# A change to a kernel

A Trainium2 kernel in raw Bass. Each change is traced through the code before it is run; then its result is given, and at the end why.

## The inputs

From the reference program:

~~~python
kernel_name = 'mk_seq_preln_d1_jaxref_r8_72a439'
_drawn_inputs = setup_inputs
def setup_inputs(seed: int=0):
    np.random.seed(seed)
    _w = jnp.asarray
    def _L0_attn_setup():
        import jax, jax.numpy as jnp
        import numpy as np
        B, N, D = (4, 512, 128)
        H, F = (16, 128)
        HD = D // H
        key = jax.random.key(seed)
        k1, k2, k3, k4, k5 = jax.random.split(key, 5)
        x = jax.random.normal(k1, (B, N, D), dtype=jnp.float32)
        W_qkv = jax.random.normal(k2, (3 * D, D), dtype=jnp.float32) * np.sqrt(2.0 / D)
        proj = jax.random.normal(k3, (H, HD, F), dtype=jnp.float32) / np.sqrt(HD)
        W_out = jax.random.normal(k4, (D, D), dtype=jnp.float32) * np.sqrt(2.0 / D)
        b_out = jnp.zeros((D,), dtype=jnp.float32)
        return {'x': x, 'W_qkv': W_qkv, 'proj': proj, 'W_out': W_out, 'b_out': b_out}
    _L0_attn_in = _L0_attn_setup()
    def _L0_ffn_setup():
        import jax, jax.numpy as jnp
        import numpy as np
        EMBED_DIM = 128
        HIDDEN_DIM = 512
        NUM_EXPERTS = 8
        TOP_K = 2
        key = jax.random.key(seed)
        ks = jax.random.split(key, 4)
        std1 = float(np.sqrt(2.0 / EMBED_DIM))
        std2 = float(np.sqrt(2.0 / HIDDEN_DIM))
        x = jax.random.normal(ks[0], (1, 256, EMBED_DIM), dtype=jnp.float32)
        w_router = jax.random.normal(ks[1], (EMBED_DIM, NUM_EXPERTS), dtype=jnp.float32) * 0.02
        w1 = jax.random.normal(ks[2], (NUM_EXPERTS, EMBED_DIM, HIDDEN_DIM), dtype=jnp.float32) * std1
        b1 = jnp.zeros((NUM_EXPERTS, HIDDEN_DIM), dtype=jnp.float32)
        w2 = jax.random.normal(ks[3], (NUM_EXPERTS, HIDDEN_DIM, EMBED_DIM), dtype=jnp.float32) * std2
        b2 = jnp.zeros((NUM_EXPERTS, EMBED_DIM), dtype=jnp.float32)
        return {'x': x, 'w_router': w_router, 'w1': w1, 'b1': b1, 'w2': w2, 'b2': b2}
    _L0_ffn_in = _L0_ffn_setup()
    _d = {'L0_attn_x': _L0_attn_in['x'], 'L0_attn_W_qkv': _L0_attn_in['W_qkv'], 'L0_attn_proj': _L0_attn_in['proj'], 'L0_attn_W_out': _L0_attn_in['W_out'], 'L0_attn_b_out': _L0_attn_in['b_out'], 'L0_ffn_w_router': _L0_ffn_in['w_router'], 'L0_ffn_w1': _L0_ffn_in['w1'], 'L0_ffn_b1': _L0_ffn_in['b1'], 'L0_ffn_w2': _L0_ffn_in['w2'], 'L0_ffn_b2': _L0_ffn_in['b2']}
    _x0 = _d['L0_attn_x']
    _d['L0_attn_x'] = jax.random.normal(jax.random.fold_in(jax.random.key(seed), 1), (8, 256, 128), dtype=_x0.dtype)
    del _x0
    return _d
def setup_inputs(seed=0):
    import zlib
    import numpy as np
    out = dict(_drawn_inputs(seed))
    spreads = {'L0_attn_b_out': (0.0, 0.1), 'L0_ffn_b1': (0.0, 0.377), 'L0_ffn_b2': (0.0, 0.378)}
    factors = {}
    for name, (base, spread) in spreads.items():
        noise = np.random.default_rng([zlib.crc32(name.encode()), seed]).standard_normal(out[name].shape)
        drawn = base * np.exp(spread * noise) if base else spread * noise
        out[name] = jnp.asarray(drawn.astype(out[name].dtype))
    for name, factor in factors.items():
        out[name] = (out[name] * factor).astype(out[name].dtype)
    return out
~~~

## The kernel

This version passes the check below. Parts that the changes do not touch are left out, as marked.

~~~python
import math
from contextlib import ExitStack
import concourse.bass as bass
from concourse import mybir
F32 = mybir.dt.float32
F32R = mybir.dt.float32r
BF16 = mybir.dt.bfloat16
U32 = mybir.dt.uint32
I32 = mybir.dt.int32
ALU = mybir.AluOpType
ACT = mybir.ActivationFunctionType
AX = mybir.AxisListType
P = 128
D = 128
B, N = 8, 256
T = B * N // P
TPB = N // P
H, HD, F = 16, 8, 128
G = 4
HG = H // G
# ... lines 21 to 23 left out
FR = 8
SLOT = 16
CH = 4
TC = T // CH
# ... lines 28 to 33 left out
NR = T // RT
ROW = 130
BT = 256
CAP = T * P + BT
NB = 23
TRASH = E * CAP
XG_ROWS = TRASH + BT
FAR = 1 << 20
XS = 6
# ... lines 43 to 55 stand in the diff
        def ps(name, shape):
            return ctx.enter_context(nc.psum_tensor(name, shape, F32))
        def sem(name):
            return ctx.enter_context(nc.semaphore(name))
        ident_s = sb("ident_s", [P, P])
        wqkvT_s = sb("wqkvT_s", [D, 3 * D])
# ... lines 62 to 65 left out
        w_raw = sb("w_raw", [P, 2, 2, HID])
        w1 = sb("w1", [P, E, 2, HID], F32R)
        w2 = sb("w2", [P, E, C, 2, D], F32R)
        b1_s = sb("b1_s", [P, E, C])
        b2_s = sb("b2_s", [E, D])
        upper_s = sb("upper_s", [P, P])
# ... lines 72 to 78 stand in the diff
        x_all = sb("x_all", [P, T, D])
        stats = sb("stats", [P, T, 6])
        mv = sb("mv", [P, T, 2])
        rstd = sb("rstd", [P, T])
        qk_hi = sb("qk_hi", [D, 2, T * P], F32R)
        qk_lo = sb("qk_lo", [D, 2, T * P], F32R)
        v_all = sb("v_all", [P, T, D])
        v_z = sb("v_z", [P, 2, TPB, H, 2 * SLOT])
        stack = sb("stack", [P, 2, G, 2, N], F32R)
        exps = sb("exps", [P, RING, 512])
        feats = sb("feats", [P, FR, 512])
# ... lines 90 to 92 left out
        rden = sb("rden", [P, TPB * H])
        attn = sb("attn", [P, TPB, D])
        attnT = sb("attnT", [D, N])
        stats2 = sb("stats2", [P, TPB, 6])
        mv2 = sb("mv2", [P, TPB, 2])
        rstd2 = sb("rstd2", [P, TPB])
        xn2 = sb("xn2", [P, 2, 2, RT, ROW])
        xn2T = sb("xn2T", [D, 2, N])
        lmax = sb("lmax", [P, T])
        ls = sb("ls", [P, T, E])
        lexp = sb("lexp", [P, T, E])
        lsum = sb("lsum", [P, T])
        top8 = sb("top8", [P, T, 8])
        etop = sb("etop", [P, T, 2])
        topi = sb("topi", [P, T, 8], U32)
        topf = sb("topf", [P, T, 2])
        chosen = sb("chosen", [P, T, 2, E])
        mask = sb("mask", [P, T, E], BF16)
# ... lines 111 to 114 left out
        posf = sb("posf", [P, T, 2])
        posu = sb("posu", [P, T, 2], U32)
        nblk = sb("nblk", [P, E])
        upto = sb("upto", [P, E])
        eblk = sb("eblk", [P, NB])
        first = sb("first", [P, NB])
# ... lines 121 to 126 stand in the diff
        proj_raw = feats[0:KS - 1, 4:8, :].rearrange("p a n -> p (a n)")
        xnT = exps[:, 0:2, :]
        st_f = stack[:].bitcast(F32)
        w1_f = w1[:].bitcast(F32)
        spare = w_raw[:].rearrange("p a b n -> p (a b n)")
        taken = [0]
        def of_spare(n):
            taken[0] += n
            assert taken[0] <= 4 * HID
            return spare[:, taken[0] - n:taken[0]]
# ... lines 137 to 142 stand in the diff
        pastn = of_spare(NB * E).rearrange("p (k e) -> p k e", e=E)
        st_flat = stack[:].rearrange("p k g s n -> p (k g s n)")
        w1_slot = [st_flat[:, k * 2 * HID:(k + 1) * 2 * HID].rearrange("p (h n) -> p h n", h=2) for k in range(WS)]
        w1_slot_f = [w.bitcast(F32) for w in w1_slot]
        w2_v = w2[:].rearrange("p e c h d -> p e c (h d)")
        hi_flat = qk_hi[:].rearrange("p s n -> p (s n)")
        lo_flat = qk_lo[:].rearrange("p s n -> p (s n)")
        gel = [feats[:, 2 * k:2 * k + 2, :] for k in range(GS)]
        gel_hi = [hi_flat[:, 2 * GT * k:2 * GT * (k + 1)].rearrange("p (a n) -> p a n", n=GT) for k in range(GS)]
        gel_lo = [lo_flat[:, 2 * GT * k:2 * GT * (k + 1)].rearrange("p (a n) -> p a n", n=GT) for k in range(GS)]
        x_hi = [hi_flat[:, 2 * GT * GS + BT * k:2 * GT * GS + BT * (k + 1)] for k in range(WS)]
        x_lo = [lo_flat[:, 2 * GT * GS + BT * k:2 * GT * GS + BT * (k + 1)] for k in range(WS)]
# ... lines 155 to 160 stand in the diff
            return cv[:, CV[name][0]:CV[name][1]]
        feat_ps = ps("feat_ps", [P, RING, 512])
        kv_ps = ps("kv_ps", [P, 512])
        at_ps = ps("at_ps", [P, 512])
        mix_ps = ps("mix_ps", [P, 512])
        x_ps = ps("x_ps", [P, 512])
        y_ps = [mix_ps[:].rearrange("p (j n) -> p j n", j=2), at_ps[:].rearrange("p (j n) -> p j n", j=2)]
        logit_ps = x_ps[:, 0:T * E].rearrange("p (t e) -> p t e", e=E)
        xT_ps = [x_ps, kv_ps]
        rank_ps = x_ps[:, T * E:2 * T * E].rearrange("p (t e) -> p t e", e=E)
# ... lines 171 to 175 left out
        x_in = [sem("x_in_0"), sem("x_in_1"), sem("x_in_rest")]
# ... lines 177 to 200 left out
        kvz_sb = sem("kvz_sb")
        atT_sb = sem("atT_sb")
        atok_ps = sem("atok_ps")
        den_done = sem("den_done")
        rden_done = sem("rden_done")
        attn_done = sem("attn_done")
# ... lines 207 to 212 stand in the diff
        l2_veps = sem("l2_veps")
        l2_rstd = sem("l2_rstd")
        l2_xn = sem("l2_xn")
        xn2T_ps = sem("xn2T_ps")
        xn2T_sb = sem("xn2T_sb")
        logit_mm = sem("logit_mm")
# ... lines 219 to 227 left out
        rank_done = sem("rank_done")
        pos_done = sem("pos_done")
        gates_done = sem("gates_done")
        run_done = sem("run_done")
        dest_set = sem("dest_set")
        xn2_twice = sem("xn2_twice")
        sent = [sem("sent_first"), sem("sent_second")]
        count_mm = sem("count_mm")
        list_done = sem("list_done")
# ... lines 237 to 243 stand in the diff
        bias_mm = sem("bias_mm")
        bias_done = sem("bias_done")
        w1_in = [sem(f"w1_in_{s}") for s in range(WS)]
        xg_in = [sem(f"xg_in_{s}") for s in range(XS)]
        xT_mm = sem("xT_mm")
        xhi_done = sem("xhi_done")
# ... lines 250 to 256 left out
        ysum_done = sem("ysum_done")
        yout_done = sem("yout_done")
        y_sent = [sem(f"y_sent_{s}") for s in range(YS)]
        stack_in = [sem("stack_in_even"), sem("stack_in_odd")]
        stack_first = [sem(f"stack_first_{g}") for g in range(G)]
        def xnT_bank(c):
            return x_ps if c % 2 == 0 else kv_ps
        def tiles_of(r):
            return r * RT, (r + 1) * RT
# ... lines 266 to 277 stand in the diff
            hi_v = qk_hi[:].bitcast(F32).rearrange("p s (b n) -> p s b n", n=N)
            lo_v = qk_lo[:].bitcast(F32).rearrange("p s (b n) -> p s b n", n=N)
            def stack_batch(b):
                k = b % 2
                for g in range(G):
                    there = stack_first[g] if b == 0 else stack_in[k]
                    rows = slice(32 * g, 32 * g + 32)
                    for at, src in ((0, hi_v), (32, lo_v), (64, hi_v)):
                        sp.dma_start(st_f[at:at + 32, k, g, :, :], src[rows, :, b, :]).then_inc(there, 16)
            sp.dma_start(woT_s[:], woT).then_inc(consts_in, 16)
            sp.dma_start(bout_s[:], bout).then_inc(consts_in, 16)
            sp.dma_start(wr_s[:], wr).then_inc(consts_in, 16)
            sp.dma_start(b1_s[:], b1).then_inc(consts_in, 16)
            sp.dma_start(b2_s[:], b2).then_inc(consts_in, 16)
            sp.dma_start(upper_s[:], upper).then_inc(route_in, 16)
            sp.dma_start(cv[:], cvec).then_inc(route_in, 16)
            sp.dma_start(dest_s[:], dest).then_inc(route_in, 16)
            sp.wait_ge(fill_set, 1)
            sp.dma_start(xg[TRASH:TRASH + BT, :].rearrange("(p j) w -> p j w", j=2), fill[:]).then_inc(filled, 16)
# ... lines 297 to 300 left out
            for b in range(2, B):
# ... lines 302 to 306 left out
                sp.dma_start(w_raw[:, b % 2, :, :], wcat[b]).then_inc(w_in[b % 2], 16)
            sp.wait_ge(feat_mm, B * U)
            sp.wait_ge(ends_done, 1)
            sp.wait_ge(wlo_done, 2 * E)
            sp.wait_ge(vz_done, 2 * B)
            def w1_of(k):
                s = k % WS
                if k >= WS:
                    sp.wait_ge(hid_mm, C * (k - WS + 1))
                    sp.wait_ge(gelu_done, C * (k - WS + 1))
                e = sp.value_load(ei[0:1, k:k + 1], min_val=0, max_val=E - 1)
                sp.dma_start(w1_slot_f[s], w1_f[:, bass.ds(e, 1), :, :]).then_inc(w1_in[s], 16)
                sp.dma_start(b1_blk[:, s, :], b1_s[:, bass.ds(e, 1), :]).then_inc(w1_in[s], 16)
# ... lines 320 to 327 stand in the diff
            for e in range(E):
                row = sp.value_load(endi[0:1, e:e + 1], min_val=0, max_val=TRASH)
                sp.dma_start(xg[bass.ds(row, BT), :].rearrange("(p j) w -> p j w", j=2), fill[:]).then_inc(filled, 16)
# ... lines 331 to 353 stand in the diff
            pool.memset(fill[:], 0.0).then_inc(pool_set, 1)
            pool.wait_ge(pool_set, 2)
            pool.memset(proj_st[96:97, :].bitcast(F32), 1.0).then_inc(ones_set, 1)
            pool.wait_ge(ones_set, 1)
            pool.memset(fill[:].bitcast(U32)[:, :, D], FAR).then_inc(fill_set, 1)
            pool.wait_ge(fill_set, 1)
            for c in range(CH):
                ts = slice(c * TC, (c + 1) * TC)
                pool.wait_ge(ln_mv, TC * (c + 1))
                pool.tensor_scalar(rstd[:, ts], mv[:, ts, 1], EPS, None, ALU.add).then_inc(ln_veps, 1)
                pool.wait_ge(ln_veps, c + 1)
                pool.tensor_tensor(rstd[:, ts], rstd[:, ts], half_neg[:], ALU.pow).then_inc(ln_rstd, 1)
# ... lines 366 to 375 left out
            v_src = v_all[:].rearrange("p (b j) (s l h d) -> p b l (j s) h d", j=TPB, s=2, l=2, h=HG)
# ... lines 377 to 383 left out
            def norm_of(b):
                pool.wait_ge(l2_mv, 2 * b + 2)
                pool.tensor_scalar(rstd2[:], mv2[:, :, 1], EPS, None, ALU.add).then_inc(l2_veps, 1)
                pool.wait_ge(l2_veps, b + 1)
                pool.tensor_tensor(rstd2[:], rstd2[:], half_neg[:, 0:TPB], ALU.pow).then_inc(l2_rstd, 1)
                pool.wait_ge(l2_rstd, b + 1)
                k, at = b // 2 % 2, TPB * (b % 2)
                if b >= 4:
                    pool.wait_ge(xn2T_ps, b - 3)
                    pool.wait_ge(xn2_twice, b - 3)
                    for c in range(2):
                        pool.wait_ge(sent[c], 16 * RT * (b // 2 - 1))
                for j in range(TPB):
# ... lines 397 to 405 stand in the diff
                                   ALU.subtract).then_inc(wlo_done, 1)
                pool.tensor_tensor(w2[:, e, :, 1, :], w_raw[:, e % 2, 1, :].rearrange("p (c d) -> p c d", d=D),
                                   w2[:, e, :, 0, :].bitcast(F32), ALU.subtract).then_inc(wlo_done, 1)
            def send(r, c):
                t0, t1 = tiles_of(r)
                pool.wait_ge(gates_done, r + 1)
                pool.wait_ge(pos_done, r + 1)
                pool.wait_ge(dest_set, 4 * (r + 1))
                if c:
                    pool.wait_ge(xn2_twice, 2 * (r + 1))
                else:
                    pool.wait_ge(l2_xn, t1)
                for t in range(t0, t1):
                    pool.indirect_dma_start(out=xg, out_offset=bass.IndirectOffsetOnAxis(posu[:, t, c:c + 1], 0),
                                            in_=xn2[:, r % 2, c, t - t0, :], in_offset=None, bounds_check=XG_ROWS - 1,
# ... lines 421 to 430 stand in the diff
                    pool.tensor_tensor(x_all[:], x_all[:],
                                       bout_s[:].rearrange("p (o d) -> p o d", o=1).to_broadcast((P, T, D)),
                                       ALU.add).then_inc(xb_done, 1)
                if b >= 4:
                    send((b - 4) // 2, b % 2)
                w_lo_of(b)
            norm_of(B - 2)
            send(NR - 2, 0)
            norm_of(B - 1)
# ... lines 440 to 455 stand in the diff
                for t in range(c * TC, (c + 1) * TC):
                    dve.bn_stats(stats[:, t, :], x_all[:, t, :]).then_inc(ln_stats, 1)
                dve.wait_ge(ln_stats, (c + 1) * TC)
                for t in range(c * TC, (c + 1) * TC):
                    dve.bn_aggr(mv[:, t, :], stats[:, t, :]).then_inc(ln_mv, 1)
            def norm_of(c):
                dve.wait_ge(ln_rstd, c + 1)
                if c >= 2:
                    dve.wait_ge(xnT_ps, c - 1)
                for j in range(TC):
                    t = c * TC + j
                    dve.tensor_scalar(xn[:, c % 2, j, :], x_all[:, t, :], mv[:, t, 0:1], rstd[:, t:t + 1],
                                      ALU.subtract, ALU.mult).then_inc(ln_xn, 1)
            def lo_of(c):
                dve.wait_ge(hi_done, c + 1)
                cs = slice(c * TC * P, (c + 1) * TC * P)
# ... lines 472 to 475 left out
            dve.wait_ge(x_in[0], 16)
            stats_of(0)
            dve.wait_ge(x_in[1], 16)
            stats_of(1)
            norm_of(0)
            dve.wait_ge(x_in[2], 16)
            stats_of(2)
            norm_of(1)
            stats_of(3)
            norm_of(2)
            lo_of(0)
            norm_of(3)
# ... lines 488 to 496 left out
            def l2_stats_of(b):
                dve.wait_ge(x1_done, b + 1)
                for j in range(TPB):
                    dve.bn_stats(stats2[:, j, :], x_all[:, b * TPB + j, :]).then_inc(l2_stats, 1)
            def l2_mv_of(b):
                dve.wait_ge(l2_stats, b * 2 + 2)
                for j in range(TPB):
                    dve.bn_aggr(mv2[:, j, :], stats2[:, j, :]).then_inc(l2_mv, 1)
            def den_of(b):
                dve.wait_ge(atok_ps, b + 1)
                dve.tensor_scalar(rden[:], by_head[:, :, HD], 1e-8, None, ALU.add).then_inc(den_done, 1)
# ... lines 508 to 510 left out
            def attn_of(b):
                dve.wait_ge(rden_done, b + 1)
                dve.tensor_tensor(attn[:].rearrange("p j (h d) -> p (j h) d", d=HD), by_head[:, :, 0:HD],
                                  rden[:].rearrange("p (t o) -> p t o", o=1).to_broadcast((P, TPB * H, HD)),
                                  ALU.mult).then_inc(attn_done, 1)
            def x1_of(b):
                dve.wait_ge(y_mm, b + 1)
                dve.tensor_tensor(x_b[:, b, :], mix_ps[:, 0:TPB * D], x_b[:, b, :], ALU.add).then_inc(x1_done, 1)
# ... lines 519 to 527 left out
            def lmax_of(r):
                t0, t1 = tiles_of(r)
                dve.wait_ge(logit_mm, (r + 1) * RT // TPB)
                link(dve.tensor_reduce(lmax[:, t0:t1], logit_ps[:, t0:t1, :], AX.X, ALU.max))
            def shift_of(r):
# ... lines 533 to 536 left out
            def top_of(r):
# ... lines 538 to 542 left out
            def top_index_of(r):
# ... lines 544 to 548 left out
            def topf_of(r):
# ... lines 550 to 552 left out
            def chosen_of(r):
                t0, t1 = tiles_of(r)
                linked()
                en = cvec_of("expert").rearrange("p (o e) -> p o e", o=1).to_broadcast((P, 2 * RT, E))
                tf = topf[:, t0:t1, :].rearrange("p t (c o) -> p (t c) o", o=1).to_broadcast((P, 2 * RT, E))
                link(dve.tensor_tensor(chosen[:, t0:t1].rearrange("p t c e -> p (t c) e"), en, tf, ALU.is_equal))
            def mask_of(r):
                t0, t1 = tiles_of(r)
                linked()
                dve.tensor_tensor(mask[:, t0:t1, :], chosen[:, t0:t1, 0, :], chosen[:, t0:t1, 1, :],
                                  ALU.add).then_inc(mask_done, 1)
            def run_of(r):
# ... lines 565 to 567 left out
                link(dve.tensor_reduce(part[:], by_e, AX.X, ALU.add))
# ... lines 569 to 571 left out
                else:
                    dve.wait_ge(run_done, r)
                    dve.tensor_tensor(run[:, r, :], run[:, r - 1, :], part[:], ALU.add).then_inc(run_done, 1)
            def rank_of(r):
# ... lines 576 to 578 left out
                dve.tensor_tensor(rank_s[:], rank_ps[:, t0:t1, :], base, ALU.add).then_inc(rank_done, 1)
            def prod_of(r):
                t0, t1 = tiles_of(r)
                dve.wait_ge(rank_done, r + 1)
                rank = rank_s[:].rearrange("p t (o e) -> p t o e", o=1).to_broadcast((P, RT, 2, E))
                link(dve.tensor_tensor(prod[:], chosen[:, t0:t1], rank, ALU.mult))
            def pos_of(r):
                t0, t1 = tiles_of(r)
                linked()
                link(dve.tensor_reduce(posf[:, t0:t1, :], prod[:], AX.X, ALU.add))
            def posu_of(r):
# ... lines 590 to 592 left out
            def lsum_of(r):
                t0, t1 = tiles_of(r)
                dve.wait_ge(lexp_done, 2 * r + 2)
                link(dve.tensor_reduce(lsum[:, t0:t1], lexp[:, t0:t1, :], AX.X, ALU.add))
            def rsum_of(r):
                t0, t1 = tiles_of(r)
                linked()
                link(dve.reciprocal(lsum[:, t0:t1], lsum[:, t0:t1]))
            def gates_of(r):
                t0, t1 = tiles_of(r)
                linked()
                if r >= 2:
                    for c in range(2):
# ... lines 606 to 613 stand in the diff
                    if b * U + u >= FR:
                        dve.wait_ge(feat_used, b * U + (u + 1 - FR))
                    dve.scalar_tensor_tensor(out=feats[:, u % FR, :], in0=exps[:, u % RING, :], scalar=1.0,
                                             in1=feat_ps[:, u % RING, :], op0=ALU.min, op1=ALU.max
                                             ).then_inc(feat_done, 1)
                    if b >= 2 and u == 0:
# ... lines 620 to 628 left out
                    if b in (3, 5, 7) and u in before:
                        before[u]((b - 3) // 2)
                    if b in (4, 6) and u in behind:
                        behind[u]((b - 4) // 2)
                    if b >= 1 and u == 15:
                        if b == 1:
                            dve.wait_ge(xb_done, 1)
                        x1_of(b - 1)
# ... lines 637 to 642 stand in the diff
            gates_of(r)
            rank_of(r)
            prod_of(r)
            pos_of(r)
            posu_of(r)
            den_of(B - 1)
            rden_of(B - 1)
            attn_of(B - 1)
            x1_of(B - 1)
            l2_stats_of(B - 1)
            l2_mv_of(B - 1)
            r = NR - 1
            lmax_of(r)
            shift_of(r)
            top_of(r)
            top_index_of(r)
            topf_of(r)
            chosen_of(r)
            mask_of(r)
            run_of(r)
            rank_of(r)
            prod_of(r)
            pos_of(r)
            posu_of(r)
            lsum_of(r)
            rsum_of(r)
            gates_of(r)
# ... lines 670 to 675 left out
            dve.tensor_tensor(endi[:], cnt, cvec_of("base"), ALU.add).then_inc(ends_done, 1)
            linked()
            link(dve.tensor_reduce(nblk[:], over, AX.X, ALU.add))
            linked()
            link(dve.tensor_tensor_scan(upto[:], cvec_of("one"), nblk[:], 0.0, ALU.mult, ALU.add))
            linked()
            stop = upto[:].rearrange("p (o e) -> p o e", o=1).to_broadcast((P, NB, E))
            number = cvec_of("blk").rearrange("p (k o) -> p k o", o=1).to_broadcast((P, NB, E))
            link(dve.tensor_tensor(past, stop, number, ALU.is_le))
            linked()
            link(dve.tensor_reduce(eblk[:], past, AX.X, ALU.add))
# ... lines 687 to 691 left out
            link(dve.scalar_tensor_tensor(out=rowf[:], in0=first[:], scalar=-float(BT), in1=cvec_of("blkrow"),
                                          op0=ALU.mult, op1=ALU.add))
            linked()
            link(dve.scalar_tensor_tensor(out=rowf[:], in0=eblk[:], scalar=float(CAP), in1=rowf[:], op0=ALU.mult,
                                          op1=ALU.add))
            linked()
            dve.tensor_scalar(rowi[:], rowf[:], float(TRASH), None, ALU.min).then_inc(list_done, 1)
            link(dve.tensor_tensor(gate[:], lexp[:], over_experts(lsum[:], T), ALU.mult))
            linked()
            dve.tensor_tensor(gate[:], gate[:], mask[:], ALU.mult).then_inc(gate_done, 1)
            for g in range(NG):
                dve.wait_ge(bias_mm, g + 1)
                dve.tensor_tensor(x_g[:, g, :], feat_ps[:, g, :], x_g[:, g, :], ALU.add).then_inc(bias_done, 1)
# ... lines 705 to 713 left out
                    dve.wait_ge(down_mm, k - GS + 1)
                dve.tensor_copy(gel_hi[k % GS][:, 0, :], gel[k % GS][:, 0, :]).then_inc(ghi_dve, 1)
            def gel_lo_of(k, a):
                if a:
                    dve.wait_ge(ghi_act, k + 1)
                else:
# ... lines 720 to 725 stand in the diff
                if k >= YS:
# ... lines 727 to 733 stand in the diff
            for k in range(NB):
                gel_hi_of(k)
                gel_lo_of(k, 0)
                if k + 2 < NB:
                    x_lo_of(k + 2)
# ... lines 739 to 746 stand in the diff
                act.wait_ge(xnT_ps, c + 1)
                if c >= 2:
                    act.wait_ge(v_mm, c - 1)
                act.copy(xnT[:, c % 2, :], xnT_bank(c)[:]).then_inc(xnT_sb, 1)
            def hi_of(c):
                act.wait_ge(qk_mm, c + 1)
                act.copy(qk_hi[:, :, c * TC * P:(c + 1) * TC * P],
                         feat_ps[:, 2 * (c % 2):2 * (c % 2) + 2, :]).then_inc(hi_done, 1)
            def v_of(c):
                act.wait_ge(v_mm, c + 1)
                act.copy(v_all[:, c * TC:(c + 1) * TC, :],
# ... lines 758 to 776 left out
            def xn2T_of(b):
                act.wait_ge(xn2T_ps, b + 1)
                if b >= 2:
                    act.wait_ge(logit_mm, b - 1)
                act.copy(xn2T[:, b % 2, :], x_ps[:, N:2 * N]).then_inc(xn2T_sb, 1)
            def xn2_twice_of(b):
                k, at = b // 2 % 2, TPB * (b % 2)
# ... lines 784 to 786 left out
                act.copy(xn2[:, k, 1, at:at + TPB, 0:D], xn2[:, k, 0, at:at + TPB, 0:D]).then_inc(xn2_twice, 1)
# ... lines 788 to 794 left out
            for b in range(B):
                k = b % 2
                for u in range(U):
                    act.wait_ge(feat_mm, b * U + (u + 1))
                    act.activation(exps[:, u % RING, :], feat_ps[:, u % RING, :], ACT.Exp,
                                   bias=-1.0).then_inc(exp_done, 1)
                    if b == 0 and u == 1:
# ... lines 802 to 808 stand in the diff
                    if u in (2, 3):
                        act.wait_ge(w_in[k], (b // 2) * 16 + 16)
                        if u == 2:
                            act.copy(w1[:, b, 0, :], w_raw[:, k, 0, :]).then_inc(whi_done, 1)
                        else:
                            act.copy(w2[:, b, :, 0, :],
# ... lines 815 to 829 left out
            atT_of(B - 1)
            xn2T_of(B - 2)
            xn2_twice_of(B - 2)
            attnT_of(B - 1)
            xn2T_of(B - 1)
            xn2_twice_of(B - 1)
            lexp_of(NR - 1)
            act.activation(warm[:], half_neg[:, 0:1], ACT.Gelu_apprx_tanh)
            for g in range(NG):
                act.wait_ge(gateT_ps, g + 1)
                act.copy(gate_T[:, g, :], (kv_ps, at_ps)[g % 2][0:E, :]).then_inc(gateT_sb, 1)
            def x_hi_of(k):
                act.wait_ge(xT_mm, k + 1)
                if k >= WS:
                    act.wait_ge(hid_mm, C * (k - WS + 1))
                act.copy(x_hi[k % WS], xT_ps[k % 2][:, 0:BT]).then_inc(xhi_done, 1)
# ... lines 846 to 856 stand in the diff
                if k >= GS:
                    act.wait_ge(glo_done, 2 * (k - GS + 1))
                for c in range(C):
                    act.wait_ge(hid_mm, C * k + 2 * (c // 2) + 2)
                    half = slice((c % 2) * BT, (c % 2 + 1) * BT)
                    act.activation(gel[k % GS][:, c // 2, half], feat_ps[:, 2 * (k % 2) + c // 2, half],
                                   ACT.Gelu_apprx_tanh, bias=b1_blk[:, k % WS, c:c + 1]).then_inc(gelu_done, 1)
                if k + 2 < NB:
                    x_hi_of(k + 2)
                act.wait_ge(gelu_done, C * k + C)
                if k >= GS:
                    act.wait_ge(down_mm, k - GS + 1)
                act.copy(gel_hi[k % GS][:, 1, :], gel[k % GS][:, 1, :]).then_inc(ghi_act, 1)
                if k >= 2:
# ... lines 871 to 876 stand in the diff
            for _ in range(WARM_UP):
                pe.matmul(mix_ps[:], atT[:, 0:P], atT[:], start=True, stop=True)
            pe.wait_ge(first_in, 32)
            def xnT_of(c):
                pe.wait_ge(ln_xn, TC * (c + 1))
                if c >= 2:
                    pe.wait_ge(xnT_sb, c - 1)
                for j in range(TC):
# ... lines 885 to 894 left out
            def v_of(c):
                if c:
                    pe.wait_ge(v_done, c)
                for j in range(TC):
# ... lines 899 to 926 left out
            def kv_round(k, u):
                g, j = u // 2, u % 2
                for h in range(HG):
                    mm = pe.matmul(kv_ps[32 * h:32 * h + 32, (g // 2) * F:(g // 2 + 1) * F],
                                   v_z[:, k, j, HG * g + h, :], feats[:, u, h * F:(h + 1) * F],
                                   start=(g % 2 == 0 and j == 0), stop=(g % 2 == 1 and j == 1))
                mm.then_inc(feat_used, 1)
            def attn_round(g):
                for h in range(HG):
                    mm = pe.matmul(at_ps[32 * h:32 * h + 32, (g // 2) * N:(g // 2 + 1) * N],
                                   kv_z[:, HG * g + h, :], feats[:, 2 * g + h // 2, (h % 2) * N:(h % 2 + 1) * N],
                                   start=(g % 2 == 0), stop=(g % 2 == 1))
                mm.then_inc(feat_used, 2)
            def atok_of(b):
                pe.wait_ge(atT_sb, b + 1)
                for j in range(TPB):
# ... lines 943 to 946 left out
            def attnT_of(b):
                pe.wait_ge(attn_done, b + 1)
                for j in range(TPB):
                    mm = pe.transpose(at_ps[:, j * P:(j + 1) * P], attn[:, j, :], ident_s[:])
                mm.then_inc(attnT_ps, 1)
            def y_of(b):
                pe.wait_ge(attnT_sb, b + 1)
                for j in range(TPB):
# ... lines 955 to 957 left out
            def xn2T_of(b):
                pe.wait_ge(l2_xn, b * 2 + 2)
                if b:
                    pe.wait_ge(xn2T_sb, b)
                for j in range(TPB):
                    mm = pe.transpose(x_ps[:, N + j * P:N + (j + 1) * P], xn2[:, b // 2 % 2, 0, TPB * (b % 2) + j, 0:D],
                                      ident_s[:])
                mm.then_inc(xn2T_ps, 1)
            def logits_of(b):
                pe.wait_ge(xn2T_sb, b + 1)
                for j in range(TPB):
                    mm = pe.matmul(logit_ps[:, b * TPB + j, :], xn2T[:, b % 2, j * P:(j + 1) * P], wr_s[:],
# ... lines 970 to 983 left out
            for b in range(B):
# ... lines 985 to 987 left out
                for u in range(U):
# ... lines 989 to 991 left out
                        pe.wait_ge(stack_first[u // 2], 3 * 16)
                    if b * U + u >= RING:
                        pe.wait_ge(feat_done, b * U + (u + 1 - RING))
                    feature(k, u)
                    if b == 0 and u == 0:
# ... lines 997 to 1003 stand in the diff
                    if u == 4:
# ... lines 1005 to 1019 stand in the diff
                    if b >= 1 and u == 11:
                        attnT_of(b - 1)
                    if u == 13:
                        pe.wait_ge(kvT_sb, b + 1)
                        for s in range(2):
# ... lines 1025 to 1033 left out
            pe.wait_ge(feat_done, B * U)
# ... lines 1035 to 1037 left out
            pe.wait_ge(x1_done, B - 1)
            atok_of(B - 1)
            pe.wait_ge(rank_done, NR - 1)
            xn2T_of(B - 2)
            logits_of(B - 2)
            attnT_of(B - 1)
            y_of(B - 1)
            xn2T_of(B - 1)
            logits_of(B - 1)
            ranks_of(NR - 1)
            pe.wait_ge(run_done, NR)
            pe.wait_ge(x1_done, B)
            pe.matmul(mix_ps[:, 0:E], ones_b[:], run[:, NR - 1, :], start=True, stop=True).then_inc(count_mm, 1)
            pe.wait_ge(gate_done, 1)
            for g in range(NG):
                if g >= 2:
                    pe.wait_ge(gateT_sb, g - 1)
                for t in range(TG):
                    mm = pe.transpose((kv_ps, at_ps)[g % 2][0:E, t * P:(t + 1) * P], gate[:, g * TG + t, :], ident_s[:])
                mm.then_inc(gateT_ps, 1)
            for g in range(NG):
                pe.wait_ge(gateT_sb, g + 1)
                for t in range(TG):
# ... lines 1061 to 1064 left out
            def x_of(k):
                s = k % XS
                pe.wait_ge(xg_in[s], 16 * (k // XS + 1))
                if k >= 2:
                    pe.wait_ge(xlo_done, k - 1)
                for j in range(2):
                    mm = pe.transpose(xT_ps[k % 2][:, j * P:(j + 1) * P], xgs[:, s, j, 0:D], ident_s[:])
                mm.then_inc(xT_mm, 1)
            def up(k):
# ... lines 1074 to 1077 left out
                else:
                    pe.wait_ge(bias_done, 2 * k + 2)
# ... lines 1080 to 1087 left out
            def down(k):
# ... lines 1089 to 1091 left out
                if k >= 2:
                    pe.wait_ge(yout_done, 2 * (k - 1))
                for j in range(2):
                    for c in range(C):
                        at = slice((c % 2) * BT + j * P, (c % 2) * BT + (j + 1) * P)
                        pe.matmul(y_ps[k % 2][:, j, :], gel_hi[k % GS][:, c // 2, at], w2_v[:, e, c, :],
                                  start=(c == 0), stop=False)
                        mm = pe.matmul(y_ps[k % 2][:, j, 0:D], gel_lo[k % GS][:, c // 2, at], w2_v[:, e, c, 0:D],
# ... lines 1100 to 1103 left out
            for k in range(NB):
                up(k)
                if k + 2 < NB:
# ... lines 1107 to 1109 left out
            down(NB - 2)
            down(NB - 1)
_OUT = (B, N, D)
def kernel(L0_attn_x, L0_attn_W_qkv, L0_attn_proj, L0_attn_W_out, L0_attn_b_out, L0_ffn_w_router,
           L0_ffn_w1, L0_ffn_b1, L0_ffn_w2, L0_ffn_b2):
    import numpy as np
    import concourse.bacc as bacc
    from concourse.bass_utils import run_bass_kernel_spmd
    proj = np.asarray(L0_attn_proj)
    proj3 = np.zeros((3, HG, HD, G, HG, F), proj.dtype)
    for j in range(HG):
        proj3[:, j, :, :, j, :] = proj.reshape(G, HG, HD, F)[:, j].transpose(1, 0, 2)
    w1 = np.asarray(L0_ffn_w1)
    w2 = np.asarray(L0_ffn_w2).reshape(E, C, P, D).transpose(0, 2, 1, 3).reshape(E, P, C * D)
    cvec = np.zeros((P, CV_COLS), np.float32)
# ... lines 1125 to 1131 stand in the diff
        "proj3": proj3.reshape(96, H * F),
        "woT": np.asarray(L0_attn_W_out).T.reshape(2, 2, HG, HD, D).transpose(0, 2, 1, 3, 4).reshape(D, D),
        "bout": np.tile(np.asarray(L0_attn_b_out).reshape(1, D), (P, 1)),
        "wr": np.asarray(L0_ffn_w_router),
        "wcat": np.stack([w1, w2], axis=2),
        "b1": np.asarray(L0_ffn_b1).reshape(E, C, P).transpose(2, 0, 1),
        "b2": np.asarray(L0_ffn_b2),
        "ident": np.eye(P, dtype=np.float32),
        "upper": np.triu(np.ones((P, P), np.float32), 1),
        "cvec": cvec,
        "dest": dest,
    }
    arrays = {k: np.ascontiguousarray(v) for k, v in arrays.items()}
# ... lines 1145 to 1151 stand in the diff
~~~

## The check

Each version is built for the chip and then run in the instruction-level simulator with its race detector on. The run must end, and the outputs must be finite and agree with the reference within bounds. A version can fail by a data race, a semaphore race, a deadlock, NaN or inf, wrong values, a read of memory that it has not written, or a refusal by the build. The simulator fills memory that was never written with NaN and refuses most reads of bytes that still belong to an earlier tile.

## Change 1, to the kernel above

~~~diff
--- before.py
+++ after.py
@@ -43,13 +43,14 @@
 WS = 4
 YS = 4
 GS = 3
+MS = 4
 GT = 512
 TG = GT // P
 NG = T // TG
 CV = dict(expert=(0, E), base=(E, 2 * E), thr=(2 * E, 3 * E), one=(3 * E, 4 * E),
           blk=(4 * E, 4 * E + NB), blkrow=(4 * E + NB, 4 * E + 2 * NB))
 CV_COLS = 4 * E + 2 * NB
-def build(nc, x, wqkvT, proj3, woT, bout, wr, wcat, b1, b2, ident, upper, cvec, dest, xg, out):
+def build(nc, x, wqkvT, proj3, woT, bout, wr, wcat, b1, b2, ident, upper, cvec, dest, xg, y2, out):
     with ExitStack() as ctx:
         def sb(name, shape, dt=F32):
             return ctx.enter_context(nc.sbuf_tensor(name, shape, dt))
@@ -72,7 +73,7 @@
         upper_b = sb("upper_b", [P, P], BF16)
         ones_b = sb("ones_b", [P, P], BF16)
         cv = sb("cv", [P, CV_COLS])
-        dest_s = sb("dest_s", [P, T], U32)
+        dest_s = sb("dest_s", [P, 2, T], U32)
         fill = sb("fill", [P, 2, ROW])
         half_neg = sb("half_neg", [P, TC])
         warm = sb("warm", [P, 1])
@@ -121,6 +122,7 @@
         rowf = sb("rowf", [P, NB])
         rowi = sb("rowi", [P, NB], I32)
         ei = sb("ei", [P, NB], I32)
+        tag = sb("tag", [P, MS, 2, 2])
         b1_blk = sb("b1_blk", [P, WS, C])
         endi = sb("endi", [P, E], I32)
         xn = feats[:, 0:2, :].rearrange("p k (j d) -> p k j d", d=D)
@@ -137,6 +139,7 @@
         xgs = v_all[:].rearrange("p t d -> p (t d)")[:, 0:XS * 2 * ROW].rearrange("p (s j w) -> p s j w", s=XS, j=2)
         xgs_u = xgs.bitcast(U32)
         xn2_u = xn2[:].bitcast(U32)
+        tag_u = tag[:].bitcast(U32)
         gate = of_spare(T * E).rearrange("p (t e) -> p t e", e=E)
         over = of_spare(E * E).rearrange("p (e j) -> p e j", e=E)
         past = of_spare(NB * E).rearrange("p (k e) -> p k e", e=E)
@@ -155,6 +158,7 @@
         y_sum = [exps[:, k, 0:BT].rearrange("p (j d) -> p j d", d=D) for k in range(YS)]
         y_out = [exps[:, k, BT:2 * BT].rearrange("p (j d) -> p j d", d=D) for k in range(YS)]
         gate_T = exps[0:E]
+        y_in = feats[:].rearrange("p (g c) n -> p g c n", c=2)
         x_g = x_all[:].rearrange("p (g t) d -> p g (t d)", t=TG)
         x_b = x_all[:].rearrange("p (b j) d -> p b (j d)", j=TPB)
         def cvec_of(name):
@@ -207,6 +211,11 @@
         attnT_ps = sem("attnT_ps")
         attnT_sb = sem("attnT_sb")
         y_mm = sem("y_mm")
+        tag_done = sem("tag_done")
+        y_back = [sem(f"y_back_{g}") for g in range(NG)]
+        pair_done = sem("pair_done")
+        res_done = sem("res_done")
+        stored = sem("stored")
         x1_done = sem("x1_done")
         l2_stats = sem("l2_stats")
         l2_mv = sem("l2_mv")
@@ -237,7 +246,6 @@
         ends_done = sem("ends_done")
         fill_set = sem("fill_set")
         filled = sem("filled")
-        base_in = sem("base_in")
         gate_done = sem("gate_done")
         gateT_ps = sem("gateT_ps")
         gateT_sb = sem("gateT_sb")
@@ -266,12 +274,12 @@
         block = ctx.enter_context(nc.Block())
         @block.sync
         def _(sp):
-            xt = x.rearrange("(t p) d -> p t d", p=P)
-            sp.dma_start(x_all[:, 0:TC, :], xt[:, 0:TC, :]).then_inc(x_in[0], 16)
+            xt = x.rearrange("(b p j) d -> p b (j d)", p=P, j=TPB)
+            sp.dma_start(x_b[:, 0:TC // TPB, :], xt[:, 0:TC // TPB, :]).then_inc(x_in[0], 16)
             sp.dma_start(ident_s[:], ident).then_inc(first_in, 16)
             sp.dma_start(wqkvT_s[:], wqkvT).then_inc(first_in, 16)
-            sp.dma_start(x_all[:, TC:2 * TC, :], xt[:, TC:2 * TC, :]).then_inc(x_in[1], 16)
-            sp.dma_start(x_all[:, 2 * TC:T, :], xt[:, 2 * TC:T, :]).then_inc(x_in[2], 16)
+            sp.dma_start(x_b[:, TC // TPB:TC, :], xt[:, TC // TPB:TC, :]).then_inc(x_in[1], 16)
+            sp.dma_start(x_b[:, TC:B, :], xt[:, TC:B, :]).then_inc(x_in[2], 16)
             sp.dma_start(proj_raw, proj3).then_inc(projw_in, 16)
             for k in range(2):
                 sp.dma_start(w_raw[:, k, :, :], wcat[k]).then_inc(w_in[k], 16)
@@ -320,8 +328,8 @@
             def rows_of(k):
                 s = k % XS
                 if k >= XS:
-                    sp.wait_ge(yout_done, 2 * (k - XS + 1))
-                    sp.wait_ge(y_sent[(k - XS) % YS], 32 * ((k - XS) // YS + 1))
+                    sp.wait_ge(xT_mm, k - XS + 1)
+                    sp.wait_ge(tag_done, k - XS + 1)
                 row = sp.value_load(rowi[0:1, k:k + 1], min_val=0, max_val=TRASH)
                 sp.dma_start(xgs[:, s, :, :], xg[bass.ds(row, BT), :].rearrange("(j p) w -> p j w", p=P)
                              ).then_inc(xg_in[s], 16)
@@ -331,23 +339,28 @@
             sp.wait_ge(list_done, 2)
             for k in range(2):
                 w1_of(k)
-            ov = out.rearrange("(t p) d -> p t d", p=P)
             sp.wait_ge(sent[0], 16 * T)
             sp.wait_ge(sent[1], 16 * T)
             sp.wait_ge(filled, 16 * (E + 1))
             for k in range(2):
                 rows_of(k)
-            sp.wait_ge(bias_done, NG)
-            sp.dma_start(ov, x_all[:]).then_inc(base_in, 16)
             for k in range(2, WS):
                 w1_of(k)
                 rows_of(k)
             for k in range(WS, NB):
                 rows_of(k)
                 w1_of(k)
-            sp.wait_ge(base_in, 16)
             for s in range(YS):
                 sp.wait_ge(y_sent[s], 32 * ((NB - s + YS - 1) // YS))
+            yv = y2.rearrange("(c p t) d -> p c (t d)", c=2, p=P)
+            ov = out.rearrange("(b p j) d -> p b (j d)", p=P, j=TPB)
+            for g in range(0, NG, 2):
+                sp.dma_start(y_in[:, g, :, :], yv[:, :, g * GT:(g + 1) * GT]).then_inc(y_back[g], 16)
+            for g in range(NG):
+                sp.wait_ge(res_done, g + 1)
+                per = TG // TPB
+                sp.dma_start(ov[:, g * per:(g + 1) * per, :], x_b[:, g * per:(g + 1) * per, :]).then_inc(stored, 16)
+            sp.wait_ge(stored, 16 * NG)
         @block.gpsimd
         def _(pool):
             pool.memset(half_neg[:], -0.5).then_inc(pool_set, 1)
@@ -397,9 +410,8 @@
                     t = b * TPB + j
                     pool.tensor_scalar(xn2[:, k, 0, at + j, 0:D], x_all[:, t, :], mv2[:, j, 0:1], rstd2[:, j:j + 1],
                                        ALU.subtract, ALU.mult).then_inc(l2_xn, 1)
-                ts = dest_s[:, b * TPB:(b + 1) * TPB]
                 for c in range(2):
-                    pool.tensor_copy(xn2_u[:, k, c, at:at + TPB, D], ts).then_inc(dest_set, 1)
+                    pool.tensor_copy(xn2_u[:, k, c, at:at + TPB, D], dest_s[:, c, b * TPB:(b + 1) * TPB]).then_inc(dest_set, 1)
             def w_lo_of(e):
                 pool.wait_ge(whi_done, 2 * e + 2)
                 pool.tensor_tensor(w1[:, e, 1, :], w_raw[:, e % 2, 0, :], w1_f[:, e, 0, :],
@@ -421,10 +433,10 @@
                                             oob_is_err=False).then_inc(sent[c], 16)
             v_z_of(0)
             for b in range(B):
+                if b >= 2:
+                    norm_of(b - 2)
                 if b + 1 < B:
                     v_z_of(b + 1)
-                if b >= 2:
-                    norm_of(b - 2)
                 if b == 0:
                     pool.wait_ge(consts_in, 16 * CONSTS)
                     pool.wait_ge(ln_xn, T)
@@ -440,16 +452,14 @@
             send(NR - 2, 1)
             send(NR - 1, 0)
             send(NR - 1, 1)
-            pool.wait_ge(base_in, 16)
             for k in range(NB):
                 s = k % YS
-                if k:
-                    pool.wait_ge(y_sent[(k - 1) % YS], 32 * ((k - 1) // YS + 1))
+                pool.wait_ge(tag_done, k + 1)
                 for j in range(2):
                     pool.wait_ge(yout_done, 2 * k + j + 1)
-                    pool.indirect_dma_start(out=out, out_offset=bass.IndirectOffsetOnAxis(
-                        xgs_u[:, k % XS, j, D:D + 1], 0), in_=y_out[s][:, j, :], in_offset=None, bounds_check=T * P - 1,
-                        oob_is_err=False, compute_op=ALU.add).then_inc(y_sent[s], 16)
+                    pool.indirect_dma_start(out=y2, out_offset=bass.IndirectOffsetOnAxis(tag_u[:, k % MS, j, 0:1], 0),
+                                            in_=y_out[s][:, j, :], in_offset=None, bounds_check=2 * T * P - 1,
+                                            oob_is_err=False).then_inc(y_sent[s], 16)
         @block.vector
         def _(dve):
             def stats_of(c):
@@ -606,8 +616,9 @@
                         dve.wait_ge(sent[c], 16 * RT * (r - 1))
                 rs = lsum[:, t0:t1].rearrange("p (t o) -> p t o", o=1).to_broadcast((P, RT, 2))
                 dve.tensor_tensor(xn2[:, r % 2, :, :, D + 1].rearrange("p c t -> p t c"), etop[:, t0:t1, :], rs, ALU.mult).then_inc(gates_done, 1)
-            before = {9: lmax_of, 10: shift_of, 11: top_of, 12: top_index_of, 13: topf_of, 14: chosen_of, 15: mask_of}
-            behind = {2: run_of, 3: rank_of, 4: prod_of, 5: pos_of, 6: posu_of, 7: lsum_of, 8: rsum_of, 9: gates_of}
+            before = {11: lmax_of, 12: shift_of, 13: top_of, 14: top_index_of, 15: topf_of}
+            behind = {0: chosen_of, 1: mask_of, 2: run_of, 3: lsum_of, 4: rsum_of, 5: rank_of, 6: prod_of, 7: pos_of,
+                      8: posu_of, 9: gates_of}
             for b in range(B):
                 for u in range(U):
                     dve.wait_ge(exp_done, b * U + (u + 1))
@@ -637,6 +648,8 @@
             l2_stats_of(B - 2)
             l2_mv_of(B - 2)
             r = NR - 2
+            chosen_of(r)
+            mask_of(r)
             run_of(r)
             lsum_of(r)
             rsum_of(r)
@@ -720,6 +733,11 @@
                     dve.wait_ge(ghi_dve, k + 1)
                 dve.tensor_tensor(gel_lo[k % GS][:, a, :], gel[k % GS][:, a, :], gel_hi[k % GS][:, a, :].bitcast(F32),
                                   ALU.subtract).then_inc(glo_done, 1)
+            def tag_of(k):
+                dve.wait_ge(xg_in[k % XS], 16 * (k // XS + 1))
+                if k >= MS:
+                    dve.wait_ge(y_sent[(k - MS) % YS], 32 * ((k - MS) // YS + 1))
+                dve.tensor_copy(tag[:, k % MS, :, :], xgs[:, k % XS, :, D:ROW]).then_inc(tag_done, 1)
             def y_of(k):
                 s = k % YS
                 dve.wait_ge(ysum_done, 2 * k + 2)
@@ -727,7 +745,7 @@
                     dve.wait_ge(y_sent[s], 32 * (k // YS))
                 for j in range(2):
                     dve.scalar_tensor_tensor(out=y_out[s][:, j, :], in0=y_ps[k % 2][:, j, D:2 * D],
-                                             scalar=xgs[:, k % XS, j, D + 1:D + 2], in1=y_sum[s][:, j, :],
+                                             scalar=tag[:, k % MS, j, 1:2], in1=y_sum[s][:, j, :],
                                              op0=ALU.mult, op1=ALU.add).then_inc(yout_done, 1)
             x_lo_of(0)
             x_lo_of(1)
@@ -739,8 +757,16 @@
                 gel_lo_of(k, 1)
                 if k >= 2:
                     y_of(k - 2)
+                if k:
+                    tag_of(k - 1)
             y_of(NB - 2)
+            tag_of(NB - 1)
             y_of(NB - 1)
+            for g in range(NG):
+                dve.wait_ge(y_back[g], 16)
+                dve.tensor_tensor(x_g[:, g, :], y_in[:, g, 0, :], x_g[:, g, :], ALU.add).then_inc(pair_done, 1)
+                dve.wait_ge(pair_done, g + 1)
+                dve.tensor_tensor(x_g[:, g, :], y_in[:, g, 1, :], x_g[:, g, :], ALU.add).then_inc(res_done, 1)
         @block.scalar
         def _(act):
             def xnT_of(c):
@@ -802,7 +828,7 @@
                         v_of(CH - 1)
                     if b >= 1 and u == 5:
                         atT_of(b - 1)
-                    if b >= 2 and u == 7:
+                    if b >= 2 and u == 8:
                         xn2T_of(b - 2)
                     if b >= 2 and u == 9:
                         xn2_twice_of(b - 2)
@@ -846,11 +872,12 @@
             def y_hi_of(k):
                 s = k % YS
                 act.wait_ge(down_mm, k + 1)
+                act.wait_ge(tag_done, k + 1)
                 if k >= YS:
                     act.wait_ge(yout_done, 2 * (k - YS + 1))
                 for j in range(2):
                     act.activation(y_sum[s][:, j, :], y_ps[k % 2][:, j, 0:D], ACT.Copy,
-                                   scale=xgs[:, k % XS, j, D + 1:D + 2]).then_inc(ysum_done, 1)
+                                   scale=tag[:, k % MS, j, 1:2]).then_inc(ysum_done, 1)
             x_hi_of(0)
             x_hi_of(1)
             for k in range(NB):
@@ -871,6 +898,11 @@
                     y_hi_of(k - 2)
             y_hi_of(NB - 2)
             y_hi_of(NB - 1)
+            for s in range(YS):
+                act.wait_ge(y_sent[s], 32 * ((NB - s + YS - 1) // YS))
+            yv = y2.rearrange("(c p t) d -> p c (t d)", c=2, p=P)
+            for g in range(1, NG, 2):
+                act.dma_start(y_in[:, g, :, :], yv[:, :, g * GT:(g + 1) * GT]).then_inc(y_back[g], 16)
         @block.tensor
         def _(pe):
             pe.wait_ge(zeros_set, 1)
@@ -997,7 +1029,7 @@
                         v_of(CH - 1)
                     if b >= 1 and u in (2, 3, 4):
                         attn_round(u - 1)
-                    if b in (4, 6) and u == 2:
+                    if b in (4, 6) and u == 3:
                         if b == 4:
                             pe.wait_ge(ones_done, 2)
                         ranks_of((b - 4) // 2)
@@ -1005,15 +1037,15 @@
                         pe.wait_ge(vz_done, b * 2 + 2)
                     if 4 <= u < 12:
                         kv_round(k, u - 4)
-                    if b >= 2 and u == 6:
-                        if b in (4, 6):
-                            pe.wait_ge(rank_done, (b - 4) // 2 + 1)
-                        xn2T_of(b - 2)
                     if b >= 1 and u == 7:
                         if b >= 2:
                             pe.wait_ge(x1_done, b - 1)
                         atok_of(b - 1)
                     if b >= 2 and u == 8:
+                        if b in (4, 6):
+                            pe.wait_ge(rank_done, (b - 4) // 2 + 1)
+                        xn2T_of(b - 2)
+                    if b >= 2 and u == 10:
                         if b == 2:
                             pe.wait_ge(consts_in, 16 * CONSTS)
                         logits_of(b - 2)
@@ -1125,7 +1157,8 @@
     for name, row in (("expert", np.arange(E)), ("base", CAP * np.arange(E)), ("thr", BT * np.arange(E)),
                       ("one", np.ones(E)), ("blk", np.arange(NB)), ("blkrow", BT * np.arange(NB))):
         cvec[:, CV[name][0]:CV[name][1]] = row
-    dest = (np.arange(P)[:, None] + P * np.arange(T)[None, :]).astype(np.uint32)
+    dest = (T * np.arange(P)[:, None, None] + np.arange(T)[None, None, :]
+            + T * P * np.arange(2)[None, :, None]).astype(np.uint32)
     arrays = {
         "x": np.asarray(L0_attn_x).reshape(T * P, D),
         "wqkvT": np.asarray(L0_attn_W_qkv).T,
@@ -1145,7 +1178,8 @@
     nc = bacc.Bacc("TRN2", target_bir_lowering=False, num_devices=1)
     args = [nc.dram_tensor(k, v.shape, mybir.dt.from_np(v.dtype), kind="ExternalInput").ap() for k, v in arrays.items()]
     out = nc.dram_tensor("out", (T * P, D), F32, kind="ExternalOutput").ap()
+    y2 = nc.dram_tensor("y2", (2 * T * P, D), F32, kind="Internal").ap()
     xg = nc.dram_tensor("xg", (XG_ROWS, ROW), F32, kind="Internal").ap()
-    build(nc, *args, xg, out)
+    build(nc, *args, xg, y2, out)
     r = run_bass_kernel_spmd(nc, [arrays], core_ids=[0])
     return r.results[0]["out"].reshape(B, N, D)
~~~

### Trace

1. The hunks, in order.
 - `MS = 4`, a `y2` argument, `dest_s` to [P, 2, T], new `tag` [P, 4, 2, 2], `tag_u`, `y_in` over `feats`.
 - Semaphores `tag_done`, `y_back[4]`, `pair_done`, `res_done`, `stored` added; `base_in` gone.
 - Input and output token layout becomes `(b p j)`.
 - `rows_of` waits on `xT_mm` and `tag_done`; the base store is removed; final loads of `y2` and stores to `out`.
 - Pool: `dest_s` per choice; `norm_of(b - 2)` before `v_z_of(b + 1)`; a plain scatter to `y2`.
 - DVE: `before`/`behind` reshuffled, `tag_of`, a final sum.
 - ACT: `xn2T_of` at u 8, tag as scale, odd `y_back` loads.
 - PE: ranks at u 3, `xn2T_of` at u 8, logits at u 10.
 - Host: `dest` formula, `y2` tensor.

2. Input layout. T=16, CH=4, so TC=4 and TPB=2. `x_b[:, 0:2]` is tiles 0-3, `x_b[:, 2:4]` tiles 4-7 and `x_b[:, 4:8]` tiles 8-15, matching `x_in[0..2]` and the `stats_of` calls behind them. Tile 2b+j, partition p holds token 256b+2p+j, still inside batch b. The key-value sum runs over the whole batch, so the permutation is harmless. The store uses the same `(b p j)` map.

3. Does the scatter cover `y2` exactly? `dest[p,c,t] = 16p + t + 2048c`, and `yv` reads `(c p t)` with the same strides. Each choice c carries its own column through `xn2_u[:, k, c, ..., D]`, and `dest_set` still gains two per `norm_of`, so 4(r+1) holds. All 4096 rows get one write. Filler rows carry FAR = 1048576, above `bounds_check` 4095, and are skipped. No unwritten row is left, and the removed accumulate ordering is not needed because rows are unique.

4. Tag bits. `tag_of` copies fp32 words whose first column holds integers below 2^23, which are fp32 subnormals. Could they be flushed? The Trainium skill's page on DVE scalar operands and raw-bit mode uses fp32 adds on subnormal patterns as exact integer adds, so the datapath keeps subnormals; a same-dtype copy should keep the bits. `tag_u` then reads them as U32. A small residual doubt.

5. Tag slots. Block 0 writes slot 0 in DVE trip 1. ACT waits `tag_done >= 1` in `y_hi_of(0)`; Pool waits `tag_done, k + 1` and `yout_done`. `tag_of(4)` rewrites slot 0 after `y_sent[0] >= 32`, which follows block 0's two scatters, themselves after `yout_done` 1 and 2, after `ysum_done` 2. All three readers are closed. Last: `tag_of(22)` waits `y_sent[2] >= 160`, five uses (2, 6, 10, 14, 18). The DVE read of `tag` in `y_of(k)` waits `ysum_done`, which ACT raised after `tag_done`, so even the same-engine read-after-write is covered.

6. Could `y_sent[s]` be met by the wrong DMA, now that Pool does not wait between blocks? Block k+4 is scattered only after `yout_done` of k+4, and `y_of(k+4)` first waits `y_sent[s] >= 32 * (k // YS + 1)`. Only two DMAs per slot are in flight and each wait asks for their full sum. Closed.

7. `rows_of(6)` waits `xT_mm >= 1` and `tag_done >= 1`, the only two remaining readers of `xgs` slot 0. `tag_of(0)` runs in DVE trip 1, well before `x_of(6)` in PE trip 4. `w1_of(5)`, ahead of it on the SP queue, needs block 1 only. No cycle. `tag_of(k)` needs `y_sent` of k-4, raised after `y_of(k-4)` in DVE trip k-2: earlier on the queue.

8. Tail. `y_in` overlays all eight rows of `feats`, of which `gel` uses 0-5. SP and ACT both wait the final `y_sent` totals (192, 192, 192, 160), which follow every `down_mm` and so every read of `gel`. `y_back[g]` is a separate semaphore per load. `x_g` was last written at `bias_done`; `up` waits `bias_done, 2 * k + 2`, which reaches 4, and that chain returns to DVE. `pair_done` orders the two adds, `res_done` the store. Shapes agree: [P, 512] adds, and `per` = 2 batches per store. The HWDGE load from ACT is legal.

9. Pool order. `norm_of(b - 2)` needs `l2_mv` from DVE, whose inputs come from `x1_of(b - 2)` at trip b-1, u 15. PE needs `v_z` of b at trip b, u 4, which Pool produced in trip b-1 after `norm_of(b - 3)`. `v_z_of(b + 1)` is needed only in trip b+1. Holding it behind the norm forms no cycle.

10. Bank of `x_ps`. PE writes ranks at u 3, `xn2T` at u 8 and logits at u 10. The logit reads (`lmax_of`, now u 11 of b=3) wait `logit_mm`, raised from u 10. `rank_of` reads at DVE u 5; PE's `xn2T_of` still waits `rank_done` before u 8. ACT's read at u 8 is followed by `xn2T_sb`, on which logits wait. In b=4 ranks come after `mask_of` at DVE u 1, provided `ranks_of` waits on `mask_done`; that line is left out. `mask_done` follows all reads of the logits.

11. Is the DVE chain kept? For r=0 the order is lmax, shift, top, index, topf at b=3, u 11-15, then chosen, mask, run, lsum, rsum, rank, prod, pos, posu, gates at b=4, u 0-9. r=2 gets its chosen and mask after the loop. `run_of` straight after `mask_of` already appears in the r=3 tail, and `gates_of` calls `linked()` after `rsum_of`. DVE order holds.

12. Could `lsum_of` at u 3, or the later `shift_of`/`top_of`, deadlock against `lexp_of` on ACT? ACT's call is among lines left out. PE may run RING=4 features ahead, so ACT can reach u 7 of b=4 while DVE sits at u 3; a call late in b=3 or up to that point is safe. A call before the new `top_of` at b=3, u 13 would not be. Nothing printed shows that.

13. `tag` and `dest_s` add 64 bytes each per partition; space growth is negligible. No surviving use of `base_in` is printed.

14. The printed lines close every race. The riskiest new access is the reload of `y2` into `feats`, closed by the full `y_sent` waits on both issuing queues. The unseen placement of `lexp_of` and the subnormal copy leave modest doubt. The forecast is a pass.

Verdict before the run: it passes the check (chance of passing: 81 in 100).

### Result

The version passed the check.

## Why change 1 passed

A near version deadlocked:

~~~text
DeadlockException: Deadlock detected!
simulate(): machine quiescent with 16 timeline(s) still parked — deadlock:
  Core 0: DVE waits for an instruction of its own.
  Core 0: DVE is stuck at I-2417 (TensorReduce, kernel.py:578): mask_done (Sem166) is 2 and must be >= 3. DVE I-2470 (TensorTensor, kernel.py:572) would add 1, but comes 31 instructions after this wait, on the same engine.
  Core 0: PE is stuck at I-4787 (Matmult, kernel.py:1005): mask_done (Sem166) is 2 and must be >= 3. DVE I-2470 (TensorTensor, kernel.py:572) would add 1, but comes 31 instructions after I-2417, where DVE is stuck.
[cut]
~~~

From that version to this one:

~~~diff
--- before.py
+++ after.py
@@ -649,4 +649,6 @@
             l2_mv_of(B - 2)
             r = NR - 2
+            chosen_of(r)
+            mask_of(r)
             run_of(r)
             lsum_of(r)
~~~

The rule comes from the code and the message: a wait on `mask_done` must not stand before the only increments that can meet it on the same in-order engine.

The easiest place to break was the moved `chosen_of` and `mask_of`. `before` runs at b = 3, 5, 7 (r = 0, 1, 2), but `behind` runs only at b = 4, 6 (r = 0, 1). Moving the two calls from `before` to `behind` therefore drops them for r = 2. The passing version restores them after the loop: `r = NR - 2`, `chosen_of(r)`, `mask_of(r)`, then `run_of(r)`.

The near version lacks those two lines. DVE stops at I-2417, a TensorReduce, most likely the one in `run_of(2)`, with `mask_done` at 2 of 3. The next increment, I-2470, most likely `mask_of(3)`, comes 31 instructions later on the same engine. PE I-4787, likely in `ranks_of(2)`, waits for the same 3. The wait lines themselves are left out; the message supplies them.

A semaphore wait that nothing earlier can meet would also hang the chip (not run).

The trace in hindsight. The forecast was right. Step 11 decided it: "r=2 gets its chosen and mask after the loop", exactly the lines that the near version lacks. It did not note that their absence would hang `run_of`.

Step 14 is false in "The printed lines close every race": step 10 itself leans on a `mask_done` wait in `ranks_of`, which is left out.

Step 12 rests on the left-out place of the `lexp_of` calls, and step 7 on the left-out call of `x_of`. The pass settles both for the simulator, and the tag copy of step 4 there too; on the chip that copy is not run.

To carry over. When calls move between two per-round schedules, list the rounds that each schedule serves, and check that every round run in the tail still gets the moved calls before its first wait on them.
